# A change to a kernel

A Trainium2 kernel in raw Bass. Each change is traced through the code before it is run; then its result is given, and at the end why.

## The inputs

From the reference program:

~~~python
kernel_name = 'mk_gnn_resnorm_d1_gnn_r16_9d0d69'
_drawn_inputs = setup_inputs
def setup_inputs(seed: int=0):
    np.random.seed(seed)
    _w = jnp.asarray
    def _rec_inputs():
        import jax
        import jax.numpy as jnp
        _gk = jax.random.key(seed)
        x = -0.0003713 + 1 * jax.random.normal(jax.random.fold_in(_gk, 1), (6250, 256), jnp.float32)
        src = jax.random.randint(jax.random.fold_in(_gk, 2), (100000,), 0, 6250, jnp.int32)
        dst = jax.random.randint(jax.random.fold_in(_gk, 3), (100000,), 0, 6250, jnp.int32)
        _o = jnp.argsort(dst, stable=True)
        src = src[_o]
        dst = dst[_o]
        return (x, src, dst)
    x, src, dst = _rec_inputs()
    def _L0_gnn_setup():
        import jax, jax.numpy as jnp
        import numpy as np
        N_NODES = 3125
        def _gcn_layer(h_in, W, b, src, dst, norm_edge, n_nodes):
            h = h_in @ W
            msg = h[src] * norm_edge[:, None]
            agg = jax.ops.segment_sum(msg, dst, num_segments=n_nodes)
            return agg + b
        key = jax.random.key(seed)
        ks = jax.random.split(key, 8)
        n, c_in, c_out = (N_NODES, 256, 256)
        hid = 2 * c_out
        E = 50000
        x = jax.random.normal(ks[0], (n, c_in), dtype=jnp.float32)
        edge_index = jax.random.randint(ks[1], (2, E), 0, n, dtype=jnp.int64)
        def glorot(k, fan_in, fan_out):
            s = jnp.sqrt(6.0 / (fan_in + fan_out)).astype(jnp.float32)
            return jax.random.uniform(k, (fan_in, fan_out), jnp.float32, -s, s)
        return {'x': x, 'edge_index': edge_index, 'W1': glorot(ks[2], c_in, hid), 'b1': jnp.zeros((hid,), jnp.float32), 'W2': glorot(ks[3], hid, hid), 'b2': jnp.zeros((hid,), jnp.float32), 'W3': glorot(ks[4], hid, c_out), 'b3': jnp.zeros((c_out,), jnp.float32)}
    _L0_gnn_all = _L0_gnn_setup()
    _L0_gnn_in = {k: v for k, v in _L0_gnn_all.items() if k in ('W1', 'b1', 'W2', 'b2', 'W3', 'b3')}
    del _L0_gnn_all
    return {'x': x, 'src': src, 'dst': dst, 'L0_gnn_W1': _L0_gnn_in['W1'], 'L0_gnn_b1': _L0_gnn_in['b1'], 'L0_gnn_W2': _L0_gnn_in['W2'], 'L0_gnn_b2': _L0_gnn_in['b2'], 'L0_gnn_W3': _L0_gnn_in['W3'], 'L0_gnn_b3': _L0_gnn_in['b3']}
def setup_inputs(seed=0):
    import zlib
    import numpy as np
    out = dict(_drawn_inputs(seed))
    spreads = {'L0_gnn_b1': (0.0, 0.267), 'L0_gnn_b2': (0.0, 0.1), 'L0_gnn_b3': (0.0, 0.1)}
    factors = {'L0_gnn_W1': 8.0}
    for name, (base, spread) in spreads.items():
        noise = np.random.default_rng([zlib.crc32(name.encode()), seed]).standard_normal(out[name].shape)
        drawn = base * np.exp(spread * noise) if base else spread * noise
        out[name] = jnp.asarray(drawn.astype(out[name].dtype))
    for name, factor in factors.items():
        out[name] = (out[name] * factor).astype(out[name].dtype)
    return out
~~~

## The kernel

This version passes the check below. Parts that the changes do not touch are left out, as marked.

~~~python
from contextlib import ExitStack
import concourse.bass as bass
from concourse import mybir
from concourse.alu_op_type import AluOpType as ALU
F32 = mybir.dt.float32
BF16 = mybir.dt.bfloat16
I32 = mybir.dt.int32
ACT = mybir.ActivationFunctionType
AX = mybir.AxisListType
P = 128
SLOTS = 18
FRONT = 9
GROUPS = [range(0, 1), range(1, 3), range(3, 6), range(6, 9), range(9, 12), range(12, 15), range(15, 18)]
SURE = 16
STAY = 12
USED = 4
ORDER = [*range(0, SURE - 1), *range(SURE, SLOTS), SURE - 1]
HOT_DVE = 32
HOT_ACT = 4
HALF = 64
SIDE = 4
HOT = HOT_DVE + HOT_ACT
LAST_PLACES = [(1, 2, 4), (3, 5, 5), (5, 9, 12)]
BIG = 1 << 20
DENSE_1 = 10
DENSE = 24
QUAD = 4
PARTS = 3
NONE = 255
PAIRS = 8
PIECES = [(0, 13), (13, 25), (25, 37), (37, 49)]
LN_EPS = 1e-5
def gnn_program(nc, x, src, dst, W1, b1, W2, b2, W3, b3, out):
    N, C = x.shape
    E = src.shape[0]
    HID = W1.shape[1]
    T = -(-N // P)
    LAST = N - (T - 1) * P
    CH = -(-E // P)
    RA = -(-CH // P)
    COLS = RA * P
    WHOLE = E // P
    REST = E - WHOLE * P
    SWEEP = -(-CH // SLOTS)
    HALVES = 2 * T
    LATE = (T - 1) * P
    KC, KH = C // P, HID // P
    WIDTH = [C, HID, C]
    HSTEPS = -(-CH // (2 * HOT))
    XG = 7
    XSTEPS = T // XG
    GATHER = T - DENSE
    CHUNKS = DENSE * P // (P * QUAD)
    SPAN = P * QUAD // HALF
    PER_HALF = HALF // QUAD
    QUADS = T * QUAD
    GATHER_1 = T - DENSE_1
    PER = 3
    MACRO = GATHER_1 - PER * DENSE_1
    WINDOWS = [0, GATHER_1, GATHER_1 + T]
    SHIFTS = [64, 32, 16, 8, 4, 2, 1]
    X_BY = [(0, 1), (0, 2), (1, 1), (0, 3), (1, 2), (0, 4), (1, 3)]
# ... lines 63 to 72 left out
    with ctx:
        def sb(name, shape, dt=F32):
            return ctx.enter_context(nc.sbuf_tensor(name, shape, dt))
        def sem(name):
            return ctx.enter_context(nc.semaphore(name))
        table = [nc.dram_tensor(f"table{i}", (T * P, w), F32).ap() for i, w in enumerate(WIDTH)]
        table_parts = [nc.dram_tensor("table0_parts", (T * P, PARTS * C), BF16).ap(), None,
                       nc.dram_tensor("table2_parts", (T * P, PARTS * C), BF16).ap()]
        places = nc.dram_tensor("places", (SLOTS, P), I32).ap()
        keys = nc.dram_tensor("keys", (COLS, P), I32).ap()
        built = nc.dram_tensor("built", (DENSE * P, T * P), BF16).ap()
# ... lines 84 to 109 left out
        HOT_WORDS = (HALF + HALVES) * HOT_DVE // 2
        works = made_tiles[:, :].bitcast(F32)
        work = [works[:, i * HOT_WORDS:(i + 1) * HOT_WORDS] for i in range(2)]
        ASIDE = 5
# ... lines 114 to 128 left out
        before = work[0][:, COLS:COLS + (T + 1) * RA].rearrange("p (t a) -> p t a", a=RA)
# ... lines 130 to 192 left out
        hT = sb("hT", [P, HID])
        made = sb("made", [P, HID])
        res = sb("res", [P, C])
        res_d, y3_d = agg[:, C:2 * C], aggT[:, 0:C]
# ... lines 197 to 201 left out
        ps_acc = ctx.enter_context(nc.psum_tensor("ps_acc", [P, HID], F32))
        ps_T = ctx.enter_context(nc.psum_tensor("ps_T", [P, HID], F32))
        ps_h = ctx.enter_context(nc.psum_tensor("ps_h", [P, 512], F32))
        ps_o = ctx.enter_context(nc.psum_tensor("ps_o", [P, HID], F32))
        ps_e = [ctx.enter_context(nc.psum_tensor(f"ps_e{i}", [P, 512], F32)) for i in range(2)]
        ps_d = ctx.enter_context(nc.psum_tensor("ps_d", [P, 512], F32))
        ps_l = ctx.enter_context(nc.psum_tensor("ps_l", [P, 512], F32))
# ... lines 209 to 278 left out
        o_done = sem("o_done")
        made_ready = sem("made_ready")
        made_free = sem("made_free")
        stored = sem("stored")
        y_step = sem("y_step")
        var_ready = sem("var_ready")
# ... lines 285 to 308 left out
        part_ready = sem("part_ready")
        parts_stored = sem("parts_stored")
        x_split = sem("x_split")
        x_parts_stored = sem("x_parts_stored")
# ... lines 313 to 319 left out
        X_UNITS = [(47 - 2 * i, 2, False) for i in range(22)] + [(3, 2, True), (1, 2, True), (0, 1, True)]
        X_DONE = [0, 0, 2, 5, 9, 15, 21, len(X_UNITS)]
        assert T == 49 and ASIDE == 5 and len(X_DONE) <= MACRO
        block = ctx.enter_context(nc.Block())
        def nth(phase, t):
            return phase * T + t
        def nth_of_windows(phase, t):
            return WINDOWS[phase] + t
        def flow_of_dense(k):
            return MACRO + PER + (PER + 1) * k
        def flow_in(m, b):
            return flow_of_dense(m - 1) + (b if b > 0 else -1)
        def tile_of_dense(k):
            return GATHER_1 - 1 + k
        def flow_of_last():
            return T - 2
        SIXES = (DENSE - DENSE_1) // 2
        def place_of(q, layer_1):
            if layer_1:
                return q + DENSE - DENSE_1 - 1
            return DENSE - 1 if isinstance(q, int) and q == DENSE_1 else q - DENSE_1 - 1
        def nth_window(phase, t, per, w):
            return (phase * T + t) * per + w
        def of_gather(t):
            return 2 * t - 1
        def of_dense(j):
            return 2 * j + 2
        @block.sync
        def _(sp):
            def edge_loads(to, of, shift, edges_in):
                cut = [(RA - 1) * P * P + shift, WHOLE * P + shift]
                q = WHOLE - (RA - 1) * P
                sp.dma_start(to[:, 0:RA - 1, :],
                             of[shift:cut[0]].rearrange("(a q p) -> q a p", q=P, p=P)).then_inc(edges_in, 16)
                sp.dma_start(to[0:q, RA - 1, :],
                             of[cut[0]:cut[1]].rearrange("(q p) -> q p", p=P)).then_inc(edges_in, 16)
                sp.dma_start(to[q:q + 1, RA - 1, 0:REST - shift],
                             of[cut[1]:E].rearrange("(q p) -> q p", q=1)).then_inc(edges_in, 16)
            sp.sem_inc(made_free, 1)
            sp.sem_inc(y3_free, 1)
            sp.sem_inc(y3_d_free, 1)
            for of in range(2):
                sp.sem_inc(tile_stored[of], 16 * len(PIECES))
            sp.wait_ge(cleared, 1)
            edge_loads(raw_dst, dst, 0, dst_in)
            sp.wait_ge(cleared, 2)
            edge_loads(raw_src, src, 0, src_in)
            sp.wait_ge(cleared, 3)
            edge_loads(raw_next, dst, 1, next_in)
            sp.wait_ge(cleared, 4)
            for g in range(XSTEPS):
                lo_t, hi_t = g * XG, (g + 1) * XG
                n = hi_t - lo_t - (g == XSTEPS - 1)
                sp.dma_start(xs[:, lo_t:lo_t + n, :],
                             x[lo_t * P:(lo_t + n) * P, :].rearrange("(t p) c -> p t c", p=P)).then_inc(x_in, 16)
            sp.dma_start(xs[0:LAST, T - 1, :], x[(T - 1) * P:N, :]).then_inc(x_in, 16)
            sp.wait_ge(place_done, 1)
            sp.dma_start(places[:, :], place[:, :]).then_inc(place_out, 16)
            sp.wait_ge(place_out, 16)
            sp.dma_start(src_wide, places.rearrange("(a k) p -> a k p", a=1).broadcast_to([P, SLOTS, P])).then_inc(wide_in, 16)
            sp.wait_ge(keys_made, 1)
            sp.dma_start(keys.rearrange("(a q) p -> q a p", q=P), raw_src).then_inc(keys_out, 16)
            for g in range(XSTEPS):
                by, nth_of = X_BY[g]
                sp.wait_ge(x_scaled[by], nth_of)
                sp.dma_start(table[0][g * XG * P:(g + 1) * XG * P, :].rearrange("(t p) c -> p t c", p=P),
                             xs[:, g * XG:(g + 1) * XG, :]).then_inc(table0_out, 16)
            def phases(per):
                for phase in range(3):
                    width = WIDTH[phase]
                    if phase == 0:
                        sp.wait_ge(table0_out, 16 * XSTEPS)
                    else:
                        sp.wait_ge(stored, 16 * T * phase)
                    def own_rows(t, n=None):
                        if n is None:
                            n = nth(phase, t) if per > 1 else nth_of_windows(phase, t)
                        sp.wait_ge(acc_used, n + 1)
                        if per == 1:
                            sp.wait_ge(slots_used, USED * n + 3)
                        sp.dma_start(acc[:, 0:width], table[phase][bass.ds(t * P, P), :]).then_inc(own_in, 16)
                    def store(t, s):
                        sp.wait_ge(made_ready, s + 1)
                        w = WIDTH[phase + 1]
                        sp.dma_start(table[phase + 1][bass.ds(t * P, P), :], made[:, 0:w]).then_inc(stored, 16)
                        sp.wait_ge(stored, 16 * s + 16)
                        sp.sem_inc(made_free, 1)
                    def store_built(q, j, of, piece):
                        sp.wait_ge(self_added, q + 1)
                        lo_h, hi_h = PIECES[piece]
                        sp.dma_start(built[bass.ds(j * P, P), lo_h * P:hi_h * P],
                                     making[of][:, lo_h:hi_h, :].rearrange("p h d -> p (h d)")).then_inc(tile_stored[of], 16)
                    def store_parts(t):
                        sp.wait_ge(part_ready, t + 1)
                        sp.dma_start(table_parts[2][bass.ds(t * P, P), :],
                                     parts[:, bass.ds(t, 1), :, :].rearrange("p a i c -> p (a i c)")).then_inc(parts_stored, 16)
                    def store_x_parts(u):
                        t, n, _ = X_UNITS[u]
                        sp.wait_ge(x_split, u + 1)
                        sp.dma_start(table_parts[0][t * P:(t + n) * P, :].rearrange("(t p) c -> p t c", p=P),
                                     parts[:, t:t + n, :, :].rearrange("p t i c -> p t (i c)")).then_inc(x_parts_stored, 16)
                    def residual(t, n, before):
                        if before is not None:
                            sp.wait_ge(y_step, 2 * before + 1)
                        sp.dma_start(res[0:n, :], x[bass.ds(t * P, n), :]).then_inc(res_in, 16)
                    def result(t, n):
                        sp.wait_ge(y_ready, t + 1)
                        sp.dma_start(out[bass.ds(t * P, n), :], y3[0:n, :]).then_inc(y_stored, 16)
                        sp.wait_ge(y_stored, 16 * t + 16)
                        sp.sem_inc(y3_free, 1)
                    def dense_residual(j, n, first=False):
                        if not first:
                            sp.wait_ge(y_step, 2 * of_dense(j - 1) + 1)
                        sp.dma_start(res_d[0:n, :], x[bass.ds((GATHER + j) * P, n), :]).then_inc(res_d_in, 16)
                    def dense_result(j, n):
                        sp.wait_ge(y_d_ready, j + 1)
                        sp.dma_start(out[bass.ds((GATHER + j) * P, n), :], y3_d[0:n, :]).then_inc(y_d_stored, 16)
                        sp.wait_ge(y_d_stored, 16 * j + 16)
                        sp.sem_inc(y3_d_free, 1)
                    def rows_and_store(t, s, *pieces, n=None):
                        before = t - 1 if n is None else n - 1
                        own_rows(t, n)
                        if pieces:
                            store_built(*pieces)
                        store(before, s)
                        if pieces:
                            store_built(*pieces[0:3], pieces[3] + 1)
                    def macro(m, of):
# ... lines 448 to 460 left out
                    own_rows(0)
                    if phase < 2 and per > 1:
                        with sp.Fori(1, T) as t:
                            rows_and_store(t, nth(phase, t - 1))
                        store(T - 1, nth(phase, T - 1))
                    elif phase == 0:
                        rows_and_store(1, 0)
                        for t in range(2, len(X_DONE)):
                            rows_and_store(t, t - 1)
                            for u in range(X_DONE[t - 1], X_DONE[t]):
                                store_x_parts(u)
                        with sp.Fori(len(X_DONE), MACRO) as t:
                            rows_and_store(t, t - 1)
                        macro(0, 0)
                        with sp.Fori(0, DENSE_1 // 2 - 1) as i:
                            for u in range(2):
                                macro(2 * i + u + 1, 1 - u)
                        macro(DENSE_1 - 1, 1)
                        store(tile_of_dense(DENSE_1 - 1), flow_of_last())
                        store(T - 1, T - 1)
                    elif phase == 1:
                        rows_and_store(1, nth(1, 0))
                        rows_and_store(2, nth(1, 1))
                        store_parts(0)
                        def three(i, u):
                            q = DENSE_1 + 2 * i + u
                            for b in range(3):
                                t = 6 * i + 3 * u + b + 3
                                own_rows(t)
                                for piece in ((0, 1), (2,), (3,))[b]:
                                    store_built(q, place_of(q, False), u, piece)
                                store(t - 1, nth(1, t - 1))
                                store_parts(t - 2)
                        for u in range(2):
                            three(0, u)
                        with sp.Fori(1, SIXES) as i:
                            for u in range(2):
                                three(i, u)
                        with sp.Fori(6 * SIXES + 3, T) as t:
                            rows_and_store(t, nth(1, t - 1))
                            store_parts(t - 2)
                        store_parts(T - 2)
                        store(T - 1, nth(1, T - 1))
                        store_parts(T - 1)
                    elif per > 1:
                        residual(0, P, None)
                        with sp.Fori(1, T - 1) as t:
                            own_rows(t)
                            residual(t, P, t - 1)
                            result(t - 1, P)
                        own_rows(T - 1)
                        residual(T - 1, LAST, T - 2)
                        result(T - 2, P)
                        result(T - 1, LAST)
                    else:
                        residual(0, P, None)
                        own_rows(1)
                        residual(1, P, 0)
                        dense_residual(0, P, True)
                        result(0, P)
                        with sp.Fori(2, GATHER - 1) as t:
                            result(t - 1, P)
                            dense_result(t - 2, P)
                            own_rows(t)
                            residual(t, P, of_gather(t - 1))
                            dense_residual(t - 1, P)
                        own_rows(GATHER - 1)
                        residual(GATHER - 1, P, of_gather(GATHER - 2))
                        dense_residual(DENSE - 1, LAST)
                        result(GATHER - 2, P)
                        dense_result(DENSE - 2, P)
                        result(GATHER - 1, P)
                        dense_result(DENSE - 1, LAST)
                sp.wait_ge(stored, 16 * 2 * T)
                if per > 1:
                    sp.wait_ge(y_stored, 16 * T)
                else:
                    sp.wait_ge(y_stored, 16 * GATHER)
                    sp.wait_ge(y_d_stored, 16 * DENSE)
                    sp.wait_ge(parts_stored, 16 * T)
                    sp.wait_ge(x_parts_stored, 16 * len(X_UNITS))
            sp.wait_ge(control_done, 1)
            general = sp.value_load(general_i[0:1, 0:1], min_val=0, max_val=1)
            with sp.If(general == 0):
                phases(1)
            with sp.Else():
                phases(SWEEP)
        @block.gpsimd
        def _(pool):
# ... lines 550 to 563 left out
            def gather(phase, k, of, nodes=T * P, in_parts=False):
                to, its = rows_of[phase][:, k, 0:WIDTH[phase]], table[phase]
                if in_parts:
                    to, its = rows_parts[:, k, :], table_parts[phase]
                g = next(i for i, s in enumerate(GROUPS) if k in s)
                pool.indirect_dma_start(
                    out=to, out_offset=None, in_=its[0:nodes, :],
                    in_offset=bass.IndirectOffsetOnAxis(ap=idx[:, of, k:k + 1], axis=0)).then_inc(landed[g], 16)
            def gather_if(need, phase, k, of, at_least, in_parts):
                g = next(i for i, s in enumerate(GROUPS) if k in s)
                with pool.If(need >= at_least):
                    gather(phase, k, of, in_parts=in_parts)
                with pool.Else():
                    pool.inc_swdge_sem([landed[g]], [16])
# ... lines 578 to 605 left out
            def one_window():
                for phase in range(3):
# ... lines 608 to 610 left out
                    else:
                        pool.wait_ge(stored, 16 * (T * phase - 1))
                        if phase == 2:
                            pool.wait_ge(parts_stored, 16 * (T - 1))
                        pool.sem_inc(pool_step, 1)
                        window(phase, nth_of_windows(phase, 0), WINDOWS[phase] % 2, None, LATE, phase == 2)
                        pool.wait_ge(stored, 16 * T * phase)
                        if phase == 2:
                            pool.wait_ge(parts_stored, 16 * T)
                        pool.sem_inc(pool_step, 1)
                    def two(i):
                        for u in range(2):
                            t = 2 * i + u + 1
                            need = pool.value_load(need_i[0:1, bass.ds(t, 1)], min_val=0, max_val=99)
                            window(phase, nth_of_windows(phase, t), (WINDOWS[phase] + u + 1) % 2, need,
                                   in_parts=phase == 2 or phase == 0 and first_parts)
# ... lines 627 to 647 left out
            def sweeps():
                for phase in range(3):
                    if phase == 0:
                        pool.wait_ge(table0_out, 16 * XSTEPS)
                    else:
                        pool.wait_ge(stored, 16 * T * phase)
                    pool.sem_inc(pool_step, 1)
                    if phase == 0:
# ... lines 656 to 667 left out
        def _(v_):
            v = nc.vector
            done = [0]
            def step(ins):
                done[0] += 1
                ins.then_inc(dve, 1)
                v_.wait_ge(dve, done[0])
# ... lines 675 to 703 left out
            with v_.Fori(0, HSTEPS) as i:
                for b in range(2):
                    v_.wait_ge(hot_used, 2 * i + b + 1)
                    c0 = (2 * i + b) * HOT
                    def aside(of, wide):
                        return of[:, bass.ds(c0, HOT_DVE)].rearrange("p (k c) -> p k c", c=SIDE).unsqueeze(2).broadcast_to(
                            [P, HOT_DVE // SIDE, wide, SIDE])
                    v.tensor_tensor(hot_v[b][:, :, 0:HALF, :],
# ... lines 712 to 757 left out
            def indices(base, of):
                v.tensor_copy(idx[:, of, :], srcT[:, bass.ds(base, SLOTS)]).then_inc(idx_ready, 1)
            def prepare(n, t, base, part, to=sel):
                if not isinstance(n, int) or n > 0:
                    if part == 0:
                        v_.wait_ge(slots_used, n * USED - 1)
                    else:
                        v_.wait_ge(opened, n + 1)
                k = part * FRONT
                v.scalar_tensor_tensor(to[:, k:k + FRONT, :],
                                       numbers.unsqueeze(1).broadcast_to([P, FRONT, P]),
                                       firsts[:, bass.ds(t, 1)],
                                       dstT[:, bass.ds(base + k, FRONT)].unsqueeze(2).broadcast_to([P, FRONT, P]),
                                       ALU.add, ALU.is_equal).then_inc((front_ready, back_ready)[part], 1)
            v.tensor_scalar(tile_i[:, :], srcT[:, 0:SLOTS], P.bit_length() - 1, None, ALU.arith_shift_right)
# ... lines 773 to 811 left out
            def early_and_late():
                v.tensor_tensor(late_hot, late_ids[:, :].unsqueeze(1).broadcast_to([P, SLOTS, P]),
                                srcT[:, 0:SLOTS].unsqueeze(2).broadcast_to([P, SLOTS, P]), ALU.is_equal)
                v.tensor_tensor(first_hot, few[:, :].unsqueeze(1).broadcast_to([P, SLOTS, P]),
                                dstT[:, 0:SLOTS].unsqueeze(2).broadcast_to([P, SLOTS, P]), ALU.is_equal).then_inc(late_made, 1)
                v.tensor_scalar(keep[:, :], srcT[:, 0:SLOTS], LATE, None, ALU.is_lt)
                step(v.tensor_scalar(above[:, 0, :], dstT[:, 0:SLOTS], 1, None, ALU.add))
                v.tensor_tensor(early_src[:, :], srcT[:, 0:SLOTS], keep[:, :], ALU.mult)
                step(v.tensor_tensor(above[:, 1, :], above[:, 0, :], keep[:, :], ALU.mult))
                step(v.tensor_scalar(early_dst[:, :], above[:, 1, :], 1, None, ALU.subtract))
            def prepare_early(n, part, to=sel):
                if part == 0:
                    v_.wait_ge(slots_used, n * USED - 1)
                else:
                    v_.wait_ge(window_done, n)
                k = part * FRONT
                v.tensor_tensor(to[:, k:k + FRONT, :], numbers.unsqueeze(1).broadcast_to([P, FRONT, P]),
                                early_dst[:, k:k + FRONT].unsqueeze(2).broadcast_to([P, FRONT, P]),
                                ALU.is_equal).then_inc((front_ready, back_ready)[part], 1)
            def take_sum(phase, n, tile, first, ps=ps_acc):
                v_.wait_ge(window_done, n + 1)
                if first:
                    v_.wait_ge(own_in, 16 * (tile + 1))
                w = WIDTH[phase]
                v.tensor_tensor(acc[:, 0:w], ps[:, 0:w], acc[:, 0:w], ALU.add).then_inc(sum_taken, 1)
            def normalize(acc_, t, used, used_to, res_, res_in_, n, seq, y3_, y3_free_, ready):
                v.scalar_tensor_tensor(y1[:, :], acc_, dinv[:, bass.ds(t, 1)], b3b[:, :], ALU.mult, ALU.add).then_inc(used, 1)
                v_.wait_ge(used, used_to)
                v_.wait_ge(res_in_, 16 * (n + 1))
# ... lines 841 to 851 left out
            def finish(t, taken, used_to, seq):
                v_.wait_ge(sum_taken, taken)
                normalize(acc[:, 0:C], t, acc_used, used_to, res[:, :], res_in, t, seq, y3[:, :], y3_free, y_ready)
            def finish_dense(j, into, seq):
                v_.wait_ge(dense_piece, len(PIECES) * (j + 1))
                normalize(ps_dense[into], GATHER + j, dense_taken, j + 3, res_d, res_d_in, j, seq, y3_d, y3_d_free, y_d_ready)
            def add_self(q, j, of):
                v_.wait_ge(pair_kept, 2 * PAIRS * (q + 1) + 2)
                its = making[of][:, bass.ds(GATHER + j, 1), :].rearrange("p a d -> p (a d)")
                v.tensor_tensor(its, its, ident[:, :], ALU.add).then_inc(self_added, 1)
            def split_x(units):
                for t, n, aside in units:
                    whole = x_aside[:, t:t + n, :] if aside else xs[:, t:t + n, :]
                    top, mid, low = (parts[:, t:t + n, i, :] for i in range(PARTS))
                    step(v.tensor_copy(top, whole))
                    step(v.scalar_tensor_tensor(ps_x[:, 0:n, :], whole, 1.0, top, ALU.mult, ALU.subtract))
                    step(v.tensor_copy(mid, ps_x[:, 0:n, :]))
                    step(v.tensor_tensor(low, ps_x[:, 0:n, :], mid, ALU.subtract))
                    v_.sem_inc(x_split, 1)
            def split(t):
                v_.wait_ge(made_ready, nth(1, t) + 1)
                top, mid, low = (parts[:, bass.ds(t, 1), i, :].rearrange("p a c -> p (a c)") for i in range(PARTS))
                v.tensor_scalar(top, ps_o[:, 0:C], dinv[:, bass.ds(t, 1)], None, ALU.mult).then_inc(split_step, 1)
                v_.wait_ge(split_step, 2 * t + 1)
                v.scalar_tensor_tensor(ps_split, ps_o[:, 0:C], dinv[:, bass.ds(t, 1)], top,
                                       ALU.mult, ALU.subtract).then_inc(o_split, 1)
                v_.wait_ge(o_split, t + 2)
                v.tensor_copy(mid, ps_split).then_inc(split_step, 1)
                v_.wait_ge(split_step, 2 * t + 2)
                v.tensor_tensor(low, ps_split, mid, ALU.subtract).then_inc(part_ready, 1)
            def shift_words():
                v_.wait_ge(kw_in, 16 * 2 * CHUNKS)
                for i, far in enumerate(SHIFTS):
                    n = P + far - 1
                    step(v.copy_predicated(kw[:, :, 0:n], bits[:, i, :].unsqueeze(2).broadcast_to([P, CHUNKS, n]),
                                           kw[:, :, far:far + n]))
            def make_keys():
                few_c = few[:, :].unsqueeze(1).broadcast_to([P, CHUNKS, P])
                fill_c = fill_i[:, :].unsqueeze(2).broadcast_to([P, CHUNKS, P])
                v.tensor_scalar(key_i, kw[:, :, 0:P], 7, NONE, ALU.arith_shift_right, ALU.bitwise_and)
                step(v.tensor_tensor(kw[:, :, P:2 * P], few_c, fill_c, ALU.is_ge))
                step(v.scalar_tensor_tensor(key_f, kw[:, :, P:2 * P], float(NONE), key_i, ALU.mult, ALU.max))
                step(v.tensor_scalar(kw[:, :, 0:P], kw[:, :, 0:P], P - 1, None, ALU.bitwise_and))
                v.tensor_copy(kw_f[:, :, P:2 * P], kw[:, :, 0:P]).then_inc(key_ready, 1)
            def one_hots(i, half_tile):
                v_.wait_ge(pair_built, PAIRS * i + 1)
                at = bass.ds(half_tile * PER_HALF, PER_HALF)
                v.tensor_tensor(hot_j, j_numbers.unsqueeze(1).broadcast_to([P, PER_HALF, QUADS]),
                                lo[:, at].unsqueeze(2).broadcast_to([P, PER_HALF, QUADS]), ALU.is_equal)
                v.tensor_tensor(hot_l, numbers.unsqueeze(1).broadcast_to([P, PER_HALF, P]),
                                hi[:, at].unsqueeze(2).broadcast_to([P, PER_HALF, P]), ALU.is_equal).then_inc(hots_ready, 1)
            def base_of(t):
                return v_.value_load(base_i[0:1, bass.ds(t, 1)], min_val=0, max_val=CH - 1)
            def one_window():
                def steady(phase, t, odd, hots=None, whole=None, units=None, last=False, in_parts=False, tile=None, next_tile=None):
# ... lines 907 to 923 left out
                def to_next(phase):
                    n = nth_of_windows(phase + 1, 0)
                    base = base_of(1)
                    prepare_early(n, 0, sel_parts if phase == 1 else sel)
                    take_sum(phase, n - 1, n - 1, True, ps_sums[(n - 1) % 2] if phase > 0 else ps_acc)
                    indices(base, 1 - WINDOWS[phase + 1] % 2)
                    prepare_early(n, 1, sel_parts if phase == 1 else sel)
# ... lines 931 to 952 left out
                def macro(m, of, odd, build=True):
                    for b in range(PER):
                        part = b - (PER - 2)
                        hots = (2 * (m + 1) + part, 2 * place_of(m + 1, True) + part) if build and part >= 0 else None
                        steady(0, MACRO + PER * m + b, (MACRO + PER * odd + b) % 2, hots,
                               (m, place_of(m, True), of) if b == 0 else None, last=not build and b == PER - 1, in_parts=True,
                               tile=T - 1 if not build and b == PER - 1 else None,
                               next_tile=T - 1 if not build and b == PER - 2 else None)
# ... lines 961 to 966 left out
                def six(i, first=False):
                    for b in range(6):
                        u, part = divmod(b, 3)
                        q = DENSE_1 + 2 * i + u
                        t = 6 * i + b + 1
                        steady(1, t, (WINDOWS[1] + b + 1) % 2,
                               (2 * q + part, 2 * place_of(q, False) + part) if part < 2 else None,
                               (q, place_of(q, False), u) if part == 2 else None)
                        if not first or b > 0:
                            split(t - 2)
# ... lines 977 to 990 left out
                def finish_gathered(t, seq):
                    n = nth_of_windows(2, t)
                    finish(t, n + 2, n + 2, seq)
                steady(2, 1, (WINDOWS[2] + 1) % 2)
                finish_gathered(0, 0)
                def pair(t, into, last=False):
                    steady(2, t, (WINDOWS[2] + into) % 2, last=last)
                    finish_gathered(t - 1, of_gather(t - 1))
                    finish_dense(t - 2, into, of_dense(t - 2))
# ... lines 1000 to 1010 left out
                    def one(w, first, prepared=False):
                        n = nth_window(phase, t, SWEEP, w)
                        if not prepared:
                            indices(w * SLOTS, 0)
                            prepare(n, t, w * SLOTS, 0)
                            prepare(n, t, w * SLOTS, 1)
                        v_.wait_ge(sum_taken, n + 1)
                        take_sum(phase, n, tile, first)
# ... lines 1019 to 1033 left out
        def _(act):
# ... lines 1035 to 1050 left out
            with act.Fori(0, HSTEPS) as i:
                for b in range(2):
# ... lines 1053 to 1055 left out
                    for c in range(HOT_ACT):
                        nc.scalar.activation(away[:, b, c, 0:HALF], steps_f[:, 0:HALF], ACT.Abs, bias=lo[:, bass.ds(c0 + c, 1)], scale=-1.0)
                        last = nc.scalar.activation(away[:, b, c, HALF:], steps_f[:, 0:HALVES], ACT.Abs,
                                                    bias=hi[:, bass.ds(c0 + c, 1)], scale=-1.0)
                    last.then_inc(away_done, 1)
                    act.wait_ge(away_done, 2 * i + b + 1)
# ... lines 1062 to 1071 left out
                    ins.then_inc(x_scaled[1], 1)
            for a in range(1, RA):
                act.wait_ge(src_turned, a + 1)
                nc.scalar.activation(srcT[:, a * P:(a + 1) * P], ps_e[a % 2][:, 0:P], ACT.Copy).then_inc(src_kept, 1)
            act.wait_ge(src_dinv_done, 1)
            for k in range(FRONT, SLOTS):
                for g, group in enumerate(GROUPS):
                    if k == group[0]:
                        act.wait_ge(landed[g], 16 * len(group))
                ins = nc.scalar.activation(rows[:, k, 0:C], rows[:, k, 0:C], ACT.Copy, scale=src_dinv[:, k:k + 1])
            ins.then_inc(back_scaled, 1)
            act.sem_inc(acc_used, 1)
            act.sem_inc(pair_kept, 2)
            act.wait_ge(weights_in, 16 * 6)
            def scale(phase, t, n, s, per):
                w = WIDTH[phase]
                act.wait_ge(sum_taken, (n + 1) * per + 1)
                act.sem_inc(act_step, 1)
                nc.scalar.activation(agg[:, 0:w], acc[:, 0:w], ACT.Copy, scale=dinv[:, bass.ds(t, 1)]).then_inc(agg_ready, 1)
                act.wait_ge(agg_ready, s + 1)
                act.sem_inc(acc_used, 1)
            def scale_dense(k, s):
                act.wait_ge(dense_1_done, k + 1)
                act.sem_inc(act_step, 1)
                nc.scalar.activation(agg_1, ps_dense_1, ACT.Copy, scale=dinv[:, bass.ds(tile_of_dense(k), 1)]).then_inc(agg_ready, 1)
                act.wait_ge(agg_ready, s + 1)
                act.sem_inc(dense_1_free, 1)
            def relu_T(ps, bias, m):
                nc.scalar.activation(hT[:, m * P:(m + 1) * P], ps, ACT.Relu,
                                     bias=bias[:, m:m + 1]).then_inc(hT_ready, 1)
            def keep_aggT(s, to, at):
                act.wait_ge(turned, s + 1)
                nc.scalar.activation(to, ps_T[:, at:at + C], ACT.Copy).then_inc(aggT_ready, 1)
            def relus(s):
                act.wait_ge(h_done, s + 1)
                for m in range(KH):
                    relu_T(ps_h[:, m * P:(m + 1) * P], b1T, m)
            def make(phase, t, s):
                w = WIDTH[phase + 1]
                act.wait_ge(o_done, s + 1)
                act.wait_ge(made_free, s + 1)
                act.sem_inc(act_step, 1)
                nc.scalar.activation(made[:, 0:w], ps_o[:, 0:w], ACT.Copy, scale=dinv[:, bass.ds(t, 1)]).then_inc(made_ready, 1)
            def tile(phase, t, n, s, per, built_half=None):
                scale(phase, t, n, s, per)
                def keep(*gs):
                    if built_half is not None:
                        keep_pairs(*built_half, range(*gs))
                keep(0, PAIRS // 2)
                if phase == 0:
                    keep_aggT(s, aggT[:, 0:C], 0)
                    keep(PAIRS // 2, PAIRS)
                    relus(s)
                else:
                    act.wait_ge(turned, s + 1)
                    for m in range(KH):
                        relu_T(ps_T[:, m * P:(m + 1) * P], b2T, m)
                    keep(PAIRS // 2, PAIRS)
                make(phase, t, s)
            def keep_keys():
                for i, bank in enumerate(key_banks):
                    act.wait_ge(key_turned, i + 1)
                    for c in range(PAIRS // 2):
                        to, at = divmod(i * PAIRS // 2 + c, CHUNKS)
                        ins = nc.scalar.activation((lo, hi)[to][:, at * P:(at + 1) * P], bank[:, c * P:(c + 1) * P], ACT.Copy)
                    ins.then_inc(key_kept, 1)
            def keep_pairs(i, turn, of, part, gs):
                for g in gs:
                    act.wait_ge(pair_built, PAIRS * i + g + 2)
                    if g == 0 and part == 0:
                        act.wait_ge(tile_stored[of], 16 * len(PIECES) * (turn + 1))
                        act.sem_inc(act_step, 1)
                    at = part * HALF + 2 * QUAD * g
                    nc.scalar.activation(making[of][:, :, at:at + 2 * QUAD].rearrange("p h (b d) -> p h b d", b=2),
                                         built_banks[g % 2][:, 0:2 * QUADS].rearrange("p (b h d) -> p h b d", b=2, d=QUAD),
                                         ACT.Copy).then_inc(pair_kept, 1)
            def load_blocks(j, into, piece):
                lo_h, hi_h = PIECES[piece]
                act.dma_start(blocks[into][:, lo_h:hi_h, :].rearrange("p h d -> p (h d)"),
                              built[bass.ds(j * P, P), lo_h * P:hi_h * P]).then_inc(blocks_in[into], 16)
            def deviation(t):
                act.wait_ge(var_ready, 2 * t + 1)
                nc.scalar.activation(sd[:, :], mv[:, 1:2], ACT.Sqrt, bias=eps[:, 0:1]).then_inc(sd_ready, 1)
            def one_window():
                with act.Fori(0, 3) as t:
                    tile(0, t, t, t, 1)
                keep_keys()
# ... lines 1159 to 1163 left out
                def first_macro():
                    for b in range(PER):
                        t = MACRO - 1 + b
                        part = b - (PER - 2)
                        tile(0, t, t, t, 1, (2 + part, 0, 1, part) if part >= 0 else None)
# ... lines 1169 to 1228 left out
                def two(j, more):
                    for into in range(2):
                        for piece in range(len(PIECES)):
                            if more:
                                act.wait_ge(dense_piece, len(PIECES) * (j + into) + piece + 1)
                                load_blocks(j + into + 2, into, piece)
                        deviation(of_gather(j + into + 1))
                        deviation(of_dense(j + into))
# ... lines 1237 to 1239 left out
            def sweeps():
                for phase in range(2):
                    with act.Fori(0, T) as t:
                        tile(phase, t, nth(phase, t), nth(phase, t), SWEEP)
                with act.Fori(0, T) as t:
                    deviation(t)
# ... lines 1246 to 1252 left out
        def _(pe):
# ... lines 1254 to 1261 left out
            def turn_edges(of, floated, turned_, kept, blocks):
                pe.wait_ge(floated, 1)
                for a in blocks:
                    if a >= 2:
                        pe.wait_ge(kept, a - 1)
                    nc.tensor.transpose(ps_e[a % 2][:, 0:P], of[:, a * P:(a + 1) * P], ident[:, :]).then_inc(turned_, 1)
# ... lines 1268 to 1275 left out
                    def add(place, tile):
                        return mm(ps_d[0:HALF, 0:HALVES], place, tile, start=False, stop=False, skip_group_check=True)
# ... lines 1278 to 1310 left out
            def add_slot(to, phase, k, first, in_parts, start, stop):
                if in_parts:
                    row = rows_parts[:, k, :] if first is None else first
                    for i in range(PARTS):
                        ins = mm(to[:, 0:C], sel_parts[:, k, :], row[:, i * C:(i + 1) * C], start=start and i == 0,
                                 stop=stop and i == PARTS - 1)
                    return ins
                w = WIDTH[phase]
                return mm(to[:, 0:w], sel[:, k, :], rows_of[phase][:, k, 0:w] if first is None else first,
                          start=start, stop=stop)
# ... lines 1321 to 1344 left out
            def turn(phase, s, of=agg, at=0):
                pe.wait_ge(agg_ready, s + 1)
                for m in range(WIDTH[phase] // P):
                    ins = nc.tensor.transpose(ps_T[:, at + m * P:at + (m + 1) * P], of[:, m * P:(m + 1) * P], ident[:, :])
                ins.then_inc(turned, 1)
            def hidden(s, of=aggT):
                pe.wait_ge(aggT_ready, s + 1)
                for m in range(KH):
                    for k in range(KC):
                        ins = mm(ps_h[:, m * P:(m + 1) * P], w1[:, k, m * P:(m + 1) * P], of[:, k * P:(k + 1) * P],
                                 start=(k == 0), stop=(k == KC - 1))
                ins.then_inc(h_done, 1)
            def product(phase, s, split_before=None):
                w = WIDTH[phase + 1]
                wt = w2 if phase == 0 else w3
                for m in range(KH):
                    pe.wait_ge(hT_ready, KH * s + m + 1)
                    if m == 0 and split_before is not None:
                        pe.wait_ge(o_split, split_before + 1)
                    ins = mm(ps_o[:, 0:w], hT[:, m * P:(m + 1) * P], wt[:, m, :], start=(m == 0), stop=(m == KH - 1))
                ins.then_inc(o_done, 1)
            def turn_keys():
                pe.wait_ge(key_ready, 1)
                for i in range(2 * CHUNKS):
                    bank, at = divmod(i, PAIRS // 2)
                    of, c = divmod(i, CHUNKS)
                    if at == 0 and bank == 2:
                        pe.wait_ge(key_kept, 1)
                    ins = nc.tensor.transpose(key_banks[bank][:, at * P:(at + 1) * P],
                                              key_f[:, c, :] if of == 0 else kw_f[:, c, P:2 * P], ident[:, :])
                    if at == PAIRS // 2 - 1:
                        ins.then_inc(key_turned, 1)
            def build(i, g):
                if g == 0:
                    pe.wait_ge(hots_ready, i + 1)
                pe.wait_ge(pair_kept, PAIRS * i + g + 1)
                for b in range(2):
                    ins = mm(built_banks[g % 2][:, b * QUADS:(b + 1) * QUADS], hot_l[:, 2 * g + b, :], hot_j[:, 2 * g + b, :],
                             start=True, stop=True)
                ins.then_inc(pair_built, 1)
            def dense(i, into, hs):
                j = 2 * i + into
                for h in hs:
                    if h == 0:
                        pe.wait_ge(blocks_in[into], 16 * len(PIECES) * (i + 1))
                        pe.wait_ge(dense_taken, j + 1)
                    counts_of = blocks[into][:, h, :]
                    for i in range(PARTS):
                        ins = mm(ps_dense[into], counts_of, parts[:, h, i, :], start=(h == 0 and i == 0),
                                 stop=(h == T - 1 and i == PARTS - 1))
                    if h in [hi_h - 1 for _, hi_h in PIECES]:
                        ins.then_inc(dense_piece, 1)
            def dense_1(k, of, hs):
                for h in hs:
                    if h == 0:
                        pe.wait_ge(self_added, k + 1)
                        pe.wait_ge(x_parts, 1)
                        pe.wait_ge(dense_1_free, k + 1)
                    for i in range(PARTS):
                        ins = mm(ps_dense_1, making[of][:, h, :], parts[:, h, i, :], start=(h == 0 and i == 0),
                                 stop=(h == T - 1 and i == PARTS - 1))
                    if h == T - 1:
                        ins.then_inc(dense_1_done, 1)
            def one_window():
                def steady(phase, t, places, beside=None, s=None, ps=None, in_parts=False, afresh=False, tile=None):
                    n = nth_of_windows(phase, t)
                    if s is None:
                        s = nth(phase, t - 1)
                    need = pe.value_load(need_i[0:1, bass.ds(t if tile is None else tile, 1)], min_val=0, max_val=99)
                    if afresh:
                        first = rows_parts[:, 0, :]
                    else:
                        at = pe.value_load(slot0_i[0:1, bass.ds(t, 1)], min_val=0, max_val=SLOTS - 1)
                        its = rows_parts if in_parts else rows_of[phase][:, :, 0:WIDTH[phase]]
                        first = its[:, bass.ds(at, 1), :].rearrange("p a w -> p (a w)")
                    at_turn, at_hidden, at_product = places
                    slots(phase, n, ORDER[0:at_turn], first, None, beside, ps, in_parts)
# ... lines 1422 to 1430 left out
                def building(i, start=1):
                    def beside(k):
                        at = ORDER.index(k)
                        if start <= at < start + PAIRS:
                            build(i, at - start)
                    return beside
                def with_dense(i, into):
                    def beside(k):
                        at = ORDER.index(k)
                        dense(i, into, range(at * T // SLOTS, (at + 1) * T // SLOTS))
                    return beside
                def first_window(phase):
                    n = nth_of_windows(phase, 0)
                    ps = ps_sums[n % 2]
                    slots(phase, n, ORDER[:-1], rows_parts[:, 0, :] if phase == 2 else rows_of[phase][:, 0, 0:WIDTH[phase]], ps=ps,
                          in_parts=phase == 2)
                    pe.wait_ge(made_ready, nth(phase, 0))
                    mm(ps[:, 0:WIDTH[phase]], late[:, :], made[:, 0:WIDTH[phase]], start=False, stop=False)
                    slots(phase, n, ORDER[-1:], None, ps=ps, in_parts=phase == 2)
                PLACES = [(5, 9, 12), (5, 9, SLOTS)]
# ... lines 1451 to 1462 left out
                DENSE_CUTS, LAST_CUTS = [0, 11, 29, T], [0, 18, T, T]
# ... lines 1464 to 1502 left out
                def six(i):
                    for b in range(6):
                        u, part = divmod(b, 3)
                        steady(1, 6 * i + b + 1, PLACES[1],
                               building(2 * (DENSE_1 + 2 * i + u) + part) if part < 2 else None,
                               ps=ps_sums[(WINDOWS[1] + b + 1) % 2])
# ... lines 1509 to 1524 left out
            def sweeps():
                def rest(phase, t, w0):
                    with pe.Fori(w0, SWEEP) as w:
                        slots(phase, nth_window(phase, t, SWEEP, w), ORDER, rows_of[phase][:, 0, 0:WIDTH[phase]])
                    if phase < 2:
                        turn(phase, nth(phase, t))
                        if phase == 0:
                            hidden(nth(phase, t))
                        product(phase, nth(phase, t))
# ... lines 1534 to 1547 left out
_INS = ['x', 'src', 'dst', 'L0_gnn_W1', 'L0_gnn_b1', 'L0_gnn_W2', 'L0_gnn_b2', 'L0_gnn_W3', 'L0_gnn_b3']
def kernel(**inputs):
# ... lines 1550 to 1555 left out
    for name in _INS:
        a = _np.ascontiguousarray(inputs[name])
        arrays[f"in_{name}_dram"] = a
        args.append(nc.dram_tensor(f"in_{name}_dram", a.shape, _mybir.dt.from_np(a.dtype), kind="ExternalInput").ap())
    out = nc.dram_tensor("out_0_dram", inputs["x"].shape, _mybir.dt.float32, kind="ExternalOutput").ap()
# ... lines 1561 to 1564 left out
~~~

## The check

Each version is built for the chip and then run in the instruction-level simulator with its race detector on. The run must end, and the outputs must be finite and agree with the reference within bounds. A version can fail by a data race, a semaphore race, a deadlock, NaN or inf, wrong values, a read of memory that it has not written, or a refusal by the build. The simulator fills memory that was never written with NaN and refuses most reads of bytes that still belong to an earlier tile. The race detector takes semaphore waits and drains, with what follows from them, as order. Queue order serves between TensorE's matmuls and transposes, except in the row-tile case below; on another engine it does not order a compute instruction's write after an earlier compute instruction's read, whatever the distance. It also counts as data races, when nothing orders them, two engines on one PSUM bank and 32-partition quadrant, reads included; two matmuls from different row tiles of one tiling mode into one bank and quadrant; and two Pool instructions in which different Q7 cores both read or both write the same 16 partitions, the cores being counted from each operand's start partition. A wait on an engine's compute instruction covers its earlier compute instructions. Most reads of SBUF or PSUM bytes last written under another tensor's name are refused, padding included.

## Change 1, to the kernel above

~~~diff
--- before.py
+++ after.py
@@ -399,9 +399,6 @@
                             sp.wait_ge(slots_used, USED * n + 3)
                         sp.dma_start(acc[:, 0:width], table[phase][bass.ds(t * P, P), :]).then_inc(own_in, 16)
                     def store(t, s):
-                        sp.wait_ge(made_ready, s + 1)
-                        w = WIDTH[phase + 1]
-                        sp.dma_start(table[phase + 1][bass.ds(t * P, P), :], made[:, 0:w]).then_inc(stored, 16)
                         sp.wait_ge(stored, 16 * s + 16)
                         sp.sem_inc(made_free, 1)
                     def store_built(q, j, of, piece):
@@ -501,6 +498,7 @@
                             store_parts(t - 2)
                         store_parts(T - 2)
                         store(T - 1, nth(1, T - 1))
+                        sp.wait_ge(parts_stored, 16 * (T - 1))
                         store_parts(T - 1)
                     elif per > 1:
                         residual(0, P, None)
@@ -1112,6 +1110,8 @@
                 act.wait_ge(made_free, s + 1)
                 act.sem_inc(act_step, 1)
                 nc.scalar.activation(made[:, 0:w], ps_o[:, 0:w], ACT.Copy, scale=dinv[:, bass.ds(t, 1)]).then_inc(made_ready, 1)
+                act.wait_ge(made_ready, s + 1)
+                act.dma_start(table[phase + 1][bass.ds(t * P, P), :], made[:, 0:w]).then_inc(stored, 16)
             def tile(phase, t, n, s, per, built_half=None):
                 scale(phase, t, n, s, per)
                 def keep(*gs):
~~~

### Trace

1. The diff, by hunk.
- Hunk 1, sync `store`: removes `sp.wait_ge(made_ready, s + 1)`, `w`, and the DMA `made` → `table[phase + 1]` that adds 16 to `stored`. The `stored` wait and the `made_free` increment stay.
- Hunk 2, sync phase 1 tail: adds `sp.wait_ge(parts_stored, 16 * (T - 1))`, which is 768, before `store_parts(48)`.
- Hunk 3, ScalarE `make`: adds `act.wait_ge(made_ready, s + 1)` and the same DMA, now issued from ACT, with 16 on `stored`.

2. Is the DMA legal? It is a plain fp32 copy from SBUF `made` to DRAM `table`, with no cast and no PSUM operand. The Trainium skill, DMA: Bandwidth & Descriptors, states that a DMA issued from ACT is HWDGE like one from SP. `t` may be a loop register. `load_blocks` uses `bass.ds(j * P, P)` on `act.dma_start` in the same form. Shapes are [128, 512] in phase 0 and [128, 256] in phase 1, equal on both sides.

3. Is `made` written before the DMA reads it? The activation increments `made_ready` once per `make`, and the new wait asks for s + 1. For s = 0 it asks 1, for s = 49 it asks 50, for s = 97 it asks 98. Only that activation increments it, so the read follows its write.

4. Is `made` overwritten while the DMA reads? `make(s + 1)` waits `made_free >= s + 2`. SP adds 1 at the start, then 1 per `store` after `stored >= 16 * s + 16`. The value s + 2 thus follows completion of DMA s. At most one store is in flight, so `stored` passes 16, 32, … 1568 in sequence and each wait value has one way to be met.

5. Are the destination rows the same? The old `t` was `store`'s tile and the new one is `make`'s tile. `make` scales by `dinv[:, bass.ds(t, 1)]`, so its `t` is the node tile held in `made`, and that is the row block the old store had to fill. The printed calls agree: `tile(0, t, t, t, 1)` against `store(t - 1, t - 1)`. With GATHER_1 = 39 and MACRO = 9, `store(tile_of_dense(9), 47)` is tile 47 at s = 47, then (48, 48). The calls in `macro` and most of ACT's `one_window` are left out.

6. What order did the removed `made_ready` wait give SP? SP now waits `stored >= 16 * s + 16`. That follows DMA s, whose issue follows `made_ready >= s + 1`. The earlier knowledge is kept through the chain.

7. What order did SP's earlier waits give the store, now lost?
- Readers of `table[phase + 1]`: `own_rows` follows `sp.wait_ge(stored, 16 * T * phase)`. Pool's first window waits 16·(49·phase − 1) and reads only `its[0:LATE]`, rows below 6144, while the last store writes tile 48, rows 6144 to 6271. No overlap.
- Each table block is written once, so no write follows an earlier read.

8. Are the `stored` increments ordered against other engines' waits? DMA s + 1 is issued after `made_free >= s + 2`, hence after SP's wait for 16·s + 16. Pool's wait for 768 could be met at 768 or, if Pool is late, after 784. The counter rises one serialized DMA at a time, so 768 always means DMAs 0 to 47 complete. That chain of `stored` and `made_free` is intact after the change.

9. Can anything deadlock? ACT's new wait is on its own preceding activation, and the DMA issue waits on nothing else. SP in `store(s)` blocks until DMA s lands, which needs `make(s)`, the same dependency as the removed wait. PE's `first_window` reads `made` after `made_ready >= 49`. It and the DMA are both reads, and the next write is still gated through `made_free` and `o_done`.

10. Hunk 2: can 768 be reached? Issued before it are `store_parts(0)`, then t − 2 for t = 3 to 44 (SIXES = 7), giving 1 to 42, then t = 45 to 48, giving 43 to 46, then 47. That is 48 DMAs, or 768. All are issued earlier on SP, so the wait is met. With DMA 48 held behind it, Pool's wait for 768 cannot be filled by part of DMA 48's increments. The branch runs only for `per == 1`, because `phase < 2 and per > 1` takes the other case first.

11. What neighbours does the new DMA have on ACT? `load_blocks` uses `blocks_in` and other buffers. In `sweeps`, `tile(phase, t, …, nth(phase, t))` matches `store(t - 1, nth(phase, t - 1))` in tile and s. No space is added.

12. Weighing. No step found a fault. The riskiest new access is the ACT DMA's read of `made`. It is closed before by `act.wait_ge(made_ready, s + 1)` and after by `act.wait_ge(made_free, s + 1)` in the next `make`. The remaining doubt is a semaphore race on `stored` or a tile mismatch in the omitted `macro` calls, and the printed lines show neither. The forecast is a pass.

Verdict before the run: it passes the check (chance of passing: 80 in 100).

### Result

The version passed the check. It also gave the right result on a Trainium2 chip.

## Why change 1 passed

A near version failed with a semaphore race:

~~~text
SemaphoreRace: SP (I-930) increments semaphore 199:parts_stored from 768 to 784 and is not ordered after Pool (I-2403)'s wait for it >= 768, which can be met by SP (I-922) (incremented it to 752), SP (I-926) (incremented it to 768) and also by SP (I-926) (incremented it to 768) and this update: on hardware the wait may pass after either.
~~~

From that version to this one:

~~~diff
--- before.py
+++ after.py
@@ -499,4 +499,5 @@
                         store_parts(T - 2)
                         store(T - 1, nth(1, T - 1))
+                        sp.wait_ge(parts_stored, 16 * (T - 1))
                         store_parts(T - 1)
                     elif per > 1:
~~~

The weakest place is `parts_stored`, which hunk 1 never names. Pool reads `table_parts[2]` after `pool.wait_ge(parts_stored, 16 * (T - 1))`, 768, which must mean tiles 0 to 47 landed.

In the starting kernel, `store(T - 1, …)` issued its DMA on SP behind `store_parts(46)` and `store_parts(47)` and waited for it. That wait, on a later DMA of the same queue, likely completed both before `store_parts(48)`. With the DMA on ACT, the `stored` wait no longer covers those two.

The near version shows the gap. I-922 (to 752), I-926 (to 768) and I-930 (to 784) are likely tiles 46, 47 and 48, and Pool's wait I-2403 can pass on I-930's increments with an earlier one unfinished. The added `sp.wait_ge(parts_stored, 16 * (T - 1))` holds tile 48 back until 48 DMAs have completed.

The Trainium skill, DMA: Bandwidth & Descriptors, states the same hazard for DMAs in flight on one semaphore. It also states that completion is not FIFO per issuing engine, so a later DMA does not always cover an earlier one. The old cover holds for 128-partition DMAs, which use all 16 engines and end in a strongly ordered increment. The near version on a chip: not run.

The trace in hindsight. Step 10 decided it: 1 + 42 + 4 + 1 = 48 DMAs, 768, all issued before the new wait, with tile 48 held behind it. It named what the wait prevents, an early fill of Pool's 768 by tile 48's increments, but did not ask why the DMA's move in the other hunks made that possible. Steps 6 and 7 listed the orders lost from `store` and missed the removed DMA's cover of earlier SP transfers, so step 12 ranked the `made` read above `parts_stored`. Step 5 rested on left-out `macro` and `one_window` lines, step 7 on the left-out `window` passing `LATE` as `nodes`. The pass and the right chip result settle the tile match; the race detector found no race on `stored`.

To carry over. When a DMA that its engine waits on moves to another engine's queue, list the DMAs issued before it on the old queue, since that wait may have been what completed them. For each of their semaphores, check any wait below the final count against the next increment.
